# Second-half layer norm: the first sequence's ln1 normalization moved from ScalarE to VectorE, with new chunk start offsets in the stage schedule

A Trainium2 kernel in raw Bass, reviewed for correctness before it was run.

## The reference

~~~python
import numpy as np
import jax
import jax.numpy as jnp
def _softmax(x, axis=-1):
    return jax.nn.softmax(x, axis=axis)
def _gelu(x):
    return jax.nn.gelu(x, approximate=True)
def _silu(x):
    return jax.nn.silu(x)
def _sigmoid(x):
    return jax.nn.sigmoid(x)
def _layernorm(x, axis=-1, eps=1e-05):
    m = jnp.mean(x, axis=axis, keepdims=True)
    v = jnp.var(x, axis=axis, keepdims=True)
    return (x - m) / jnp.sqrt(v + eps)
def _scatter_add(tgt, idx, src, axis=0):
    return tgt.at[idx].add(src)
def _segment_sum(src, seg, n):
    return jax.ops.segment_sum(src, seg, n)
kernel_name = 'mk_seq_postln_d1_jaxref_r8_c66989'
def setup_inputs(seed: int=0):
    np.random.seed(seed)
    _w = jnp.asarray
    def _L0_attn_setup():
        import jax, jax.numpy as jnp
        import numpy as np
        D_MODEL = 128
        N_HEADS = 16
        D_HEAD = D_MODEL // N_HEADS
        M_SLOPE = 0.5
        BATCH = 2
        SEQ = 256
        def _alibi_bias(n_heads, seq_len, m, dtype):
            slopes = m ** jnp.arange(n_heads, dtype=dtype)
            pos = jnp.arange(seq_len, dtype=dtype)
            dist = jnp.abs(pos[:, None] - pos[None, :])
            return -dist[None, :, :] * slopes[:, None, None]
        key = jax.random.key(seed)
        k1, k2, k3 = jax.random.split(key, 3)
        x = jax.random.normal(k1, (BATCH, SEQ, D_MODEL), dtype=jnp.float32)
        qkv_w = jax.random.normal(k2, (3 * D_MODEL, D_MODEL), dtype=jnp.float32) * (1.0 / np.sqrt(D_MODEL))
        qkv_b = jnp.zeros((3 * D_MODEL,), dtype=jnp.float32)
        out_w = jax.random.normal(k3, (D_MODEL, D_MODEL), dtype=jnp.float32) * (1.0 / np.sqrt(D_MODEL))
        out_b = jnp.zeros((D_MODEL,), dtype=jnp.float32)
        return {'x': x, 'qkv_w': qkv_w, 'qkv_b': qkv_b, 'out_w': out_w, 'out_b': out_b}
    _L0_attn_in = _L0_attn_setup()
    def _L0_ffn_setup():
        import jax, jax.numpy as jnp
        import numpy as np
        S_LEN, BATCH, HIDDEN = (256, 2, 128)
        N_HEADS, N_KV = (16, 8)
        N_EXP, TOP_K, CAP_F = (8, 2, 1.25)
        FFN = 512
        HEAD_DIM = HIDDEN // N_HEADS
        Q_PER_KV = N_HEADS // N_KV
        EPS = 1e-05
        NEG = -1000000000.0
        def _ln(x, w, b):
            mu = jnp.mean(x, -1, keepdims=True)
            var = jnp.var(x, -1, keepdims=True)
            return (x - mu) * jax.lax.rsqrt(var + EPS) * w + b
        def _forward(hidden_states, ln1_weight, ln1_bias, ln2_weight, ln2_bias, qkv_weight, proj_weight, router_weight, moe_w1, moe_w2):
            S, B, H = hidden_states.shape
            ln1 = _ln(hidden_states, ln1_weight, ln1_bias)
            qkv = (ln1 @ qkv_weight.T).reshape(S, B, N_KV, (Q_PER_KV + 2) * HEAD_DIM)
            q_dim = Q_PER_KV * HEAD_DIM
            q = qkv[..., :q_dim].reshape(S, B, N_HEADS, HEAD_DIM)
            k = jnp.repeat(qkv[..., q_dim:q_dim + HEAD_DIM], Q_PER_KV, axis=2)
            v = jnp.repeat(qkv[..., q_dim + HEAD_DIM:], Q_PER_KV, axis=2)
            scores = jnp.einsum('sbhd,tbhd->bhst', q, k) / jnp.sqrt(jnp.float32(HEAD_DIM))
            causal = jnp.tril(jnp.ones((S, S), bool))
            attn = jax.nn.softmax(jnp.where(causal[None, None], scores, NEG), axis=-1)
            attn_out = jnp.einsum('bhst,tbhd->sbhd', attn, v).reshape(S, B, H)
            hidden_after_attn = hidden_states + attn_out @ proj_weight.T
            x = _ln(hidden_after_attn, ln2_weight, ln2_bias).reshape(-1, H)
            N = S * B
            probs = jax.nn.softmax(x.astype(jnp.float32) @ router_weight, axis=-1)
            top_p, top_i = jax.lax.top_k(probs, TOP_K)
            top_p = top_p / jnp.sum(top_p, -1, keepdims=True)
            flat_exp = top_i.reshape(-1)
            order = jnp.argsort(flat_exp)
            sorted_exp = flat_exp[order]
            counts = jnp.bincount(sorted_exp, length=N_EXP)
            offsets = jnp.concatenate([jnp.zeros((1,), counts.dtype), jnp.cumsum(counts)])
            within = jnp.arange(N * TOP_K) - offsets[sorted_exp]
            cap = int(np.ceil(N * TOP_K / N_EXP * CAP_F))
            keep = within < cap
            slot = jnp.where(keep, sorted_exp * cap + within, N_EXP * cap)
            tok_id = order // TOP_K
            padded_tokens = jnp.zeros((N_EXP * cap + 1, H), x.dtype).at[slot].set(x[tok_id])[:-1]
            padded_probs = jnp.zeros((N_EXP * cap + 1,), jnp.float32).at[slot].set(top_p.reshape(-1)[order])[:-1]
            padded_ids = jnp.zeros((N_EXP * cap + 1,), jnp.int32).at[slot].set(tok_id.astype(jnp.int32))[:-1]
            exp_in = padded_tokens.reshape(N_EXP, cap, H)
            act = jax.nn.gelu(jnp.einsum('ech,ehf->ecf', exp_in, moe_w1), approximate=False)
            exp_out = jnp.einsum('ecf,efh->ech', act, moe_w2).reshape(N_EXP * cap, H)
            weighted = exp_out * padded_probs[:, None].astype(exp_out.dtype)
            moe = jnp.zeros((N, H), exp_out.dtype).at[padded_ids].add(weighted)
            return hidden_after_attn + moe.reshape(S, B, H)
        ks = jax.random.split(jax.random.key(seed), 6)
        qkv_out = N_KV * (Q_PER_KV + 2) * HEAD_DIM
        sc = 0.02
        return {'hidden_states': jax.random.normal(ks[0], (S_LEN, BATCH, HIDDEN), jnp.float32), 'ln1_weight': jnp.ones((HIDDEN,), jnp.float32), 'ln1_bias': jnp.zeros((HIDDEN,), jnp.float32), 'ln2_weight': jnp.ones((HIDDEN,), jnp.float32), 'ln2_bias': jnp.zeros((HIDDEN,), jnp.float32), 'qkv_weight': jax.random.normal(ks[1], (qkv_out, HIDDEN), jnp.float32) * sc, 'proj_weight': jax.random.normal(ks[2], (HIDDEN, HIDDEN), jnp.float32) * sc, 'router_weight': jax.random.normal(ks[3], (HIDDEN, N_EXP), jnp.float32) * sc, 'moe_w1': jax.random.normal(ks[4], (N_EXP, HIDDEN, FFN), jnp.float32) * sc, 'moe_w2': jax.random.normal(ks[5], (N_EXP, FFN, HIDDEN), jnp.float32) * sc}
    _L0_ffn_in = _L0_ffn_setup()
    _d = {'L0_attn_x': _L0_attn_in['x'], 'L0_attn_qkv_w': _L0_attn_in['qkv_w'], 'L0_attn_qkv_b': _L0_attn_in['qkv_b'], 'L0_attn_out_w': _L0_attn_in['out_w'], 'L0_attn_out_b': _L0_attn_in['out_b'], 'L0_ffn_ln1_weight': _L0_ffn_in['ln1_weight'], 'L0_ffn_ln1_bias': _L0_ffn_in['ln1_bias'], 'L0_ffn_ln2_weight': _L0_ffn_in['ln2_weight'], 'L0_ffn_ln2_bias': _L0_ffn_in['ln2_bias'], 'L0_ffn_qkv_weight': _L0_ffn_in['qkv_weight'], 'L0_ffn_proj_weight': _L0_ffn_in['proj_weight'], 'L0_ffn_router_weight': _L0_ffn_in['router_weight'], 'L0_ffn_moe_w1': _L0_ffn_in['moe_w1'], 'L0_ffn_moe_w2': _L0_ffn_in['moe_w2']}
    _x0 = _d['L0_attn_x']
    _d['L0_attn_x'] = jax.random.normal(jax.random.fold_in(jax.random.key(seed), 1), (2, 1024, 128), dtype=_x0.dtype)
    del _x0
    return _d
def reference(L0_attn_x, L0_attn_qkv_w, L0_attn_qkv_b, L0_attn_out_w, L0_attn_out_b, L0_ffn_ln1_weight, L0_ffn_ln1_bias, L0_ffn_ln2_weight, L0_ffn_ln2_bias, L0_ffn_qkv_weight, L0_ffn_proj_weight, L0_ffn_router_weight, L0_ffn_moe_w1, L0_ffn_moe_w2):
    def _L0_attn_ref(x, qkv_w, qkv_b, out_w, out_b):
        import jax, jax.numpy as jnp
        import numpy as np
        D_MODEL = 128
        N_HEADS = 16
        D_HEAD = D_MODEL // N_HEADS
        M_SLOPE = 0.5
        BATCH = 2
        SEQ = 256
        def _alibi_bias(n_heads, seq_len, m, dtype):
            slopes = m ** jnp.arange(n_heads, dtype=dtype)
            pos = jnp.arange(seq_len, dtype=dtype)
            dist = jnp.abs(pos[:, None] - pos[None, :])
            return -dist[None, :, :] * slopes[:, None, None]
        batch, seq_len, d_model = x.shape
        qkv = x @ qkv_w.T + qkv_b
        qkv = qkv.reshape(batch, seq_len, N_HEADS, 3 * D_HEAD).transpose(0, 2, 1, 3)
        q, k, v = jnp.split(qkv, 3, axis=-1)
        scale = jnp.sqrt(jnp.asarray(D_HEAD, dtype=x.dtype))
        scores = jnp.einsum('bhid,bhjd->bhij', q, k) / scale
        scores = scores + _alibi_bias(N_HEADS, seq_len, M_SLOPE, x.dtype)[None]
        attn = jax.nn.softmax(scores, axis=-1)
        out = jnp.einsum('bhij,bhjd->bhid', attn, v)
        out = out.transpose(0, 2, 1, 3).reshape(batch, seq_len, d_model)
        return out @ out_w.T + out_b
    def _L0_ffn_ref(hidden_states, ln1_weight, ln1_bias, ln2_weight, ln2_bias, qkv_weight, proj_weight, router_weight, moe_w1, moe_w2):
        import jax, jax.numpy as jnp
        import numpy as np
        S_LEN, BATCH, HIDDEN = (256, 2, 128)
        N_HEADS, N_KV = (16, 8)
        N_EXP, TOP_K, CAP_F = (8, 2, 1.25)
        FFN = 512
        HEAD_DIM = HIDDEN // N_HEADS
        Q_PER_KV = N_HEADS // N_KV
        EPS = 1e-05
        NEG = -1000000000.0
        def _ln(x, w, b):
            mu = jnp.mean(x, -1, keepdims=True)
            var = jnp.var(x, -1, keepdims=True)
            return (x - mu) * jax.lax.rsqrt(var + EPS) * w + b
        def _forward(hidden_states, ln1_weight, ln1_bias, ln2_weight, ln2_bias, qkv_weight, proj_weight, router_weight, moe_w1, moe_w2):
            S, B, H = hidden_states.shape
            ln1 = _ln(hidden_states, ln1_weight, ln1_bias)
            qkv = (ln1 @ qkv_weight.T).reshape(S, B, N_KV, (Q_PER_KV + 2) * HEAD_DIM)
            q_dim = Q_PER_KV * HEAD_DIM
            q = qkv[..., :q_dim].reshape(S, B, N_HEADS, HEAD_DIM)
            k = jnp.repeat(qkv[..., q_dim:q_dim + HEAD_DIM], Q_PER_KV, axis=2)
            v = jnp.repeat(qkv[..., q_dim + HEAD_DIM:], Q_PER_KV, axis=2)
            scores = jnp.einsum('sbhd,tbhd->bhst', q, k) / jnp.sqrt(jnp.float32(HEAD_DIM))
            causal = jnp.tril(jnp.ones((S, S), bool))
            attn = jax.nn.softmax(jnp.where(causal[None, None], scores, NEG), axis=-1)
            attn_out = jnp.einsum('bhst,tbhd->sbhd', attn, v).reshape(S, B, H)
            hidden_after_attn = hidden_states + attn_out @ proj_weight.T
            x = _ln(hidden_after_attn, ln2_weight, ln2_bias).reshape(-1, H)
            N = S * B
            probs = jax.nn.softmax(x.astype(jnp.float32) @ router_weight, axis=-1)
            top_p, top_i = jax.lax.top_k(probs, TOP_K)
            top_p = top_p / jnp.sum(top_p, -1, keepdims=True)
            flat_exp = top_i.reshape(-1)
            order = jnp.argsort(flat_exp)
            sorted_exp = flat_exp[order]
            counts = jnp.bincount(sorted_exp, length=N_EXP)
            offsets = jnp.concatenate([jnp.zeros((1,), counts.dtype), jnp.cumsum(counts)])
            within = jnp.arange(N * TOP_K) - offsets[sorted_exp]
            cap = int(np.ceil(N * TOP_K / N_EXP * CAP_F))
            keep = within < cap
            slot = jnp.where(keep, sorted_exp * cap + within, N_EXP * cap)
            tok_id = order // TOP_K
            padded_tokens = jnp.zeros((N_EXP * cap + 1, H), x.dtype).at[slot].set(x[tok_id])[:-1]
            padded_probs = jnp.zeros((N_EXP * cap + 1,), jnp.float32).at[slot].set(top_p.reshape(-1)[order])[:-1]
            padded_ids = jnp.zeros((N_EXP * cap + 1,), jnp.int32).at[slot].set(tok_id.astype(jnp.int32))[:-1]
            exp_in = padded_tokens.reshape(N_EXP, cap, H)
            act = jax.nn.gelu(jnp.einsum('ech,ehf->ecf', exp_in, moe_w1), approximate=False)
            exp_out = jnp.einsum('ecf,efh->ech', act, moe_w2).reshape(N_EXP * cap, H)
            weighted = exp_out * padded_probs[:, None].astype(exp_out.dtype)
            moe = jnp.zeros((N, H), exp_out.dtype).at[padded_ids].add(weighted)
            return hidden_after_attn + moe.reshape(S, B, H)
        return _forward(hidden_states, ln1_weight, ln1_bias, ln2_weight, ln2_bias, qkv_weight, proj_weight, router_weight, moe_w1, moe_w2)
    x = L0_attn_x
    x = _layernorm(x + _L0_attn_ref(x, L0_attn_qkv_w, L0_attn_qkv_b, L0_attn_out_w, L0_attn_out_b), axis=-1)
    x = _layernorm(x + _L0_ffn_ref(x, L0_ffn_ln1_weight, L0_ffn_ln1_bias, L0_ffn_ln2_weight, L0_ffn_ln2_bias, L0_ffn_qkv_weight, L0_ffn_proj_weight, L0_ffn_router_weight, L0_ffn_moe_w1, L0_ffn_moe_w2), axis=-1)
    return x
_drawn_inputs = setup_inputs
def setup_inputs(seed=0):
    import zlib
    import numpy as np
    out = dict(_drawn_inputs(seed))
    spreads = {'L0_attn_qkv_b': (0.0, 0.1),
     'L0_attn_out_b': (0.0, 0.1),
     'L0_ffn_ln1_weight': (1.0, 0.6),
     'L0_ffn_ln1_bias': (0.0, 0.8),
     'L0_ffn_ln2_weight': (1.0, 0.6),
     'L0_ffn_ln2_bias': (0.0, 0.8)}
    factors = {'L0_ffn_router_weight': 3.366, 'L0_ffn_moe_w1': 2.905, 'L0_ffn_moe_w2': 2.873}
    for name, (base, spread) in spreads.items():
        noise = np.random.default_rng([zlib.crc32(name.encode()), seed]).standard_normal(out[name].shape)
        drawn = base * np.exp(spread * noise) if base else spread * noise
        out[name] = jnp.asarray(drawn.astype(out[name].dtype))
    for name, factor in factors.items():
        out[name] = (out[name] * factor).astype(out[name].dtype)
    return out
~~~

## The kernel before

This version passed the check below.

Parts that the change does not touch are left out, as marked.

~~~python
from contextlib import ExitStack
import concourse.bass as bass
from concourse import mybir
F32 = mybir.dt.float32
BF16 = mybir.dt.bfloat16
U32 = mybir.dt.uint32
I32 = mybir.dt.int32
ALU = mybir.AluOpType
ACT = mybir.ActivationFunctionType
AX = mybir.AxisListType
P = 128
S = 2
N = 1024
D = 128
H = 16
DH = D // H
NB = N // P
NT = S * NB
UNITS = S * H
HALF = N // 2
QUARTER = N // 4
LAG = 2
SCALE = float(DH) ** -0.5
PARTS = 3
PRODUCTS = PARTS * PARTS * DH
ROW_ALIBI = PRODUCTS
ROW_MAX = ROW_ALIBI + 3 * NB
K_MAX = ROW_MAX
K_EXP = ROW_MAX + PARTS
SLOTS = 4
LOADS = 8
def attention_and_prep(nc, t, keep):
    with ExitStack() as ctx:
        def sb(name, shape, dt=F32):
            return ctx.enter_context(nc.sbuf_tensor(name, shape, dt))
        def sem(name):
            return ctx.enter_context(nc.semaphore(name))
        ps = ctx.enter_context(nc.psum_tensor("ps", [P, 8, 512], F32))
# ... lines 39 to 91 left out
        TURNS = (UNITS - 4) // SLOTS
# ... lines 93 to 209 left out
        def _(pool):
# ... lines 211 to 226 left out
            def split_max(m, slot):
# ... lines 228 to 230 left out
                if not (isinstance(m, int) and m < 2):
                    pool.wait_ge(max_saved, 16 * m - 16)
                pool.tensor_tensor(out[:, 0, :], src, no_bits[:], ALU.add).then_inc(split, 1)
                pool.wait_ge(split, 3 * m + 1)
                pool.tensor_tensor(rst, src, out[:, 0, :], ALU.subtract).then_inc(split, 1)
                pool.wait_ge(split, 3 * m + 2)
                pool.tensor_tensor(out[:, 1, :], rst, no_bits[:], ALU.add).then_inc(split, 1)
                pool.wait_ge(split, 3 * m + 3)
                pool.tensor_tensor(out[:, 2, :], rst, out[:, 1, :], ALU.subtract).then_inc(max_split, 1)
            pool.wait_ge(v_kept, NT // 4)
            copy_v(0, 0)
# ... lines 242 to 367 left out
        def _(act):
# ... lines 369 to 375 left out
            for y in range(8):
# ... lines 377 to 381 left out
                act.activation(proj[:, b, :], ps[:, 5 + y % 3, :], ACT.Identity,
                               bias=(bias_q_scaled[:, 0:1] if c == 0 else bias_qk[:, 1:2]),
                               scale=(SCALE if c == 0 else 1.0)).then_inc(qf_ready, 1)
                act.wait_ge(qf_ready, y + 1)
                if y >= 4:
# ... lines 387 to 402 left out
            def body(m, slot):
                for j in range(NB):
                    act.wait_ge(s_full, m * NB + (j + 1))
                    if not (first(m) and j < 4):
                        act.wait_ge(pv_done, NB * m + (j - 3))
                    act.activation(probs[:, j % 4, :], ps_s[j % 2].rearrange("p a n -> p (a n)"),
                                   ACT.Exp).then_inc(p_ready, 1)
                    if j == 1 and not first(m):
                        keep_out(m - 1)
                    if j == 2 and has_next(m, 1):
                        keep_max(m + 1, (slot + 1) % 4)
            each_unit(act, body)
            keep_out(UNITS - 1)
        @block.vector
        def _(dve):
# ... lines 418 to 424 left out
            for c in range(2):
                dve.tensor_tensor(bias_spread[:, c, :].rearrange("p (h d) -> p h d", h=H), bias_all[:, :, c, :],
                                  ident[:].rearrange("p (h d) -> p h d", h=H), ALU.mult).then_inc(bias_chain, 1)
            dve.wait_ge(bias_chain, 2)
            dve.tensor_reduce(bias_qk[:], bias_spread[:], AX.X, ALU.add).then_inc(bq_ready, 1)
            dve.wait_ge(bq_ready, 1)
            dve.tensor_scalar(bias_q_scaled[:], bias_qk[:, 0:1], SCALE, None, ALU.mult).then_inc(bq_ready, 1)
            dve.wait_ge(v_ones, 1)
            for g in range(2, 4):
                dve.wait_ge(x_turned, g + 1)
                dve.tensor_copy(x_t[:, g * 512:(g + 1) * 512], ps[:, 1 + g, :]).then_inc(x_kept[g // 2], 1)
            def third_part(y):
                dve.wait_ge(q2_ready, y + 1)
                dve.wait_ge(r1_ready, y + 1)
                dve.tensor_tensor(parts[:, y % 4, 2, :], rest[:, y % 2, :], parts[:, y % 4, 1, :],
                                  ALU.subtract).then_inc(q3_ready, 1)
            for y in range(8):
                b = y % 2
                dve.wait_ge(q1_ready, y + 1)
                if y >= 2:
                    dve.wait_ge(q3_ready, y - 1)
                dve.tensor_tensor(rest[:, b, :], proj[:, b, :], parts[:, y % 4, 0, :], ALU.subtract).then_inc(r1_ready, 1)
                if y >= 1:
                    third_part(y - 1)
                if y % 2 == 1:
# ... lines 450 to 452 left out
                    for a in range(4):
                        last = dve.tensor_tensor(
                            v_all[:, s * H:(s + 1) * H, blk + a, 0:DH],
                            ps[:, 1 + gv, a * P:(a + 1) * P].rearrange("p (h d) -> p h d", h=H),
                            bias_all[:, :, 2, :], ALU.add)
                    last.then_inc(v_kept, 1)
            third_part(7)
            dve.wait_ge(late_turned, 1)
# ... lines 461 to 471 left out
            def join_max(m, slot):
                dve.wait_ge(mx_used, 16 * m + 16)
                if not (isinstance(m, int) and m < 2):
                    dve.wait_ge(maxt_full, m - 1)
                dve.tensor_reduce(row_max[:, slot % 2, :], max_half[:, slot % 2, :, :], AX.X,
                                  ALU.max).then_inc(max_done, 1)
            def keep_tokens(m):
                v = ps_c[:, 0:P].rearrange("p (b c r) -> p b c r", b=2, c=4)
                dve.wait_ge(tok_full, m + 1)
                if not first(m):
                    dve.wait_ge(tok_kept, m)
                dve.reciprocal(recip[:], v[:, :, :, DH]).then_inc(recip_done, 1)
                dve.wait_ge(recip_done, m + 1)
                out = head_out[:, :, bass.ds(m, 1), :].rearrange("p (c b) o d -> p b c (o d)", b=2)
                dve.tensor_tensor(out, v[:, :, :, 0:DH], recip[:].unsqueeze(3).broadcast_to([P, 2, 4, DH]),
                                  ALU.mult).then_inc(tok_kept, 1)
            for m in range(2):
                for g in range(16):
                    reduce_bank(m, m, g)
                join_max(m, m)
            def body(m, slot):
                if has_next(m, 2):
                    dve.wait_ge(max_done, m + 1)
                for g in range(16):
                    if has_next(m, 2):
                        reduce_bank(m + 2, (slot + 2) % 4, g)
                    if g == 11 and not first(m):
                        keep_tokens(m - 1)
                if has_next(m, 2):
                    join_max(m + 2, (slot + 2) % 4)
            each_unit(dve, body)
            keep_tokens(UNITS - 1)
EXPERTS = 8
TOP = 2
CAP = 640
CT = CAP // P
F = 512
FT = F // P
KV = 8
QKV = 256
TC = 4
CHUNKS = NT // TC
PER_S = CHUNKS // S
TS = NT // S
EPS = 1e-5
XW = D + 2
TO = D
WEIGHT = D + 1
LATE_DMAS = 9 + 4 + EXPERTS + TOP * NT // 8
(TURN_HEADS, PROJECT, ROOT0, NORM0, ROOT1, NORM1, KEEP_L, QKV_KEPT, MIX, PROJECT2, ROOT2, NORM2,
 LOGITS, EXP_LOGITS, ROUTE) = range(15)
STAGES = ROUTE + 1
STARTS = (0, 0, 1, 2)
def each_stage(run):
    for step in range(STAGES + max(STARTS)):
        for c in range(CHUNKS):
            if 0 <= step - STARTS[c] < STAGES:
                run(step - STARTS[c], c)
def late_buffers(sb):
    return {
        "wo_nat": sb("wo_nat", [P, D]), "wq_nat": sb("wq_nat", [P, 2, D]), "wp_nat": sb("wp_nat", [P, D]),
        "wo_t": sb("wo_t", [D, D]), "wq_t": sb("wq_t", [D, QKV]), "wp_t": sb("wp_t", [D, D]),
        "wv_t": sb("wv_t", [D, D]),
        "out_b": sb("out_b_row", [P, D]),
        "router": sb("router", [D, EXPERTS]),
        "ln": sb("ln_columns", [D, 4]),
        "before": sb("before", [P, P], BF16),
        "expert_rank": sb("expert_rank", [P, TS * EXPERTS]),
        "expert_base": sb("expert_base", [P, TS * EXPERTS]),
        "to_row": sb("to_row", [P, TOP, NT]),
        "ones": sb("ones", [P, P], BF16),
        "eps": sb("eps", [P, 1]),
        "zeros": sb("zeros", [P, 8 * D]),
        "blank": sb("blank", [P, CT, XW]),
        "w1": [sb(f"w1_{u}", [D, F]) for u in range(2)],
        "w2": [sb(f"w2_{u}", [P, FT, D]) for u in range(2)],
    }
def second_half(nc, t, keep):
    with ExitStack() as ctx:
        def sb(name, shape, dt=F32):
            return ctx.enter_context(nc.sbuf_tensor(name, shape, dt))
        def sem(name):
            return ctx.enter_context(nc.semaphore(name))
        ps = ctx.enter_context(nc.psum_tensor("ps2", [P, 8, 512], F32))
        x_tok, ident, head_out = keep["x_tok"], keep["ident"], keep["head_out"]
        wo_t, wq_t, wp_t, router, ln = (keep[k] for k in ("wo_t", "wq_t", "wp_t", "router", "ln"))
        before, ones, eps, w1, w2 = (keep[k] for k in ("before", "ones", "eps", "w1", "w2"))
        turned = sb("turned", [P, CHUNKS, TC * P])
        x1 = sb("x1", [P, NT, D])
        l1 = sb("l1", [P, NT, D])
        qkv = sb("qkv", [P, NT, QKV])
        att = sb("att", [P, NT, D])
        hid = sb("hid", [P, NT, D])
        base = sb("base", [P, NT, D])
        row_of = [sb(f"row_of{k}", [P, NT, XW]) for k in range(TOP)]
        stats = sb("stats", [P, NT, 6])
        mv = [sb(f"mv{i}", [P, NT, 2]) for i in range(4)]
        std = [sb(f"std{i}", [P, NT]) for i in range(4)]
        rstd = [sb(f"rstd{i}", [P, NT]) for i in range(4)]
        shift = [sb(f"shift{i}", [P, NT]) for i in range(4)]
        prod = sb("prod", [P, TC, 2, D])
        mix = sb("mix", [P, TC, 2, D])
        sc = [sb(f"sc{c}", [P, TC, 2, H]) for c in range(PER_S)]
        sc_max = sb("sc_max", [P, TC, H])
        sc_e = [sb(f"sc_e{c}", [P, TC, 2, H]) for c in range(PER_S)]
        sc_sum = sb("sc_sum", [P, TC, H])
        sc_p = sb("sc_p", [P, TC, 2, H])
# ... lines 579 to 590 left out
        fits = sb("fits", [P, TS * EXPERTS])
        slot_of = sb("slot_of", [P, PER_S, TC * EXPERTS])
        picked = sb("picked", [P, TOP, TS * EXPERTS])
        slot_f = sb("slot_f", [P, TOP * TS])
# ... lines 595 to 606 left out
        a_ready, a_summed = sem("a_ready"), sem("a_summed")
        var_ready, std_ready, scale_ready = ([sem(f"{n}{i}") for i in range(4)]
                                             for n in ("var_ready", "std_ready", "scale_ready"))
        x1_ready, l1_ready = sem("x1_ready"), sem("l1_ready")
        l_turned, l_kept = sem("l_turned"), sem("l_kept")
        qkv_ready, qkv_kept = sem("qkv_ready2"), sem("qkv_kept")
# ... lines 613 to 628 left out
        E_ = EXPERTS
        block = ctx.enter_context(nc.Block())
        def tiles(c):
            return range(TC * c, TC * (c + 1))
        def chunk(c):
            return slice(TC * c, TC * (c + 1))
        def each_expert(eng, body):
# ... lines 636 to 644 left out
        def _(sp):
# ... lines 646 to 667 left out
            for g in range(CHUNKS):
                sp.wait_ge(normed, g + 1)
                s, blk = TC * g // NB, TC * g % NB
                sp.dma_start(t["out"][s, blk * P:(blk + TC) * P, :].rearrange("(a p) d -> p a d", p=P),
                             base[:, chunk(g), :]).then_inc(written, 16)
            sp.wait_ge(written, 16 * CHUNKS)
        @block.gpsimd
        def _(pool):
            for k in range(TOP):
                pool.tensor_copy(row_of[k][:, :, TO], keep["to_row"][:, k, :]).then_inc(rows_ready, 1)
            def run(stage, c):
                s = c // PER_S
                if stage == LOGITS:
                    pool.wait_ge(x2_ready, c + 1)
                    pool.tensor_copy(row_of[1][:, chunk(c), 0:D], row_of[0][:, chunk(c), 0:D]).then_inc(rows_ready, 1)
                if stage == ROUTE and c % PER_S == PER_S - 1:
                    pool.wait_ge(rows_ready, TOP + c + 1)
# ... lines 685 to 692 left out
            for c in range(CHUNKS):
                pool.wait_ge(hid_ready, c + 1)
                pool.tensor_tensor(base[:, chunk(c), :], hid[:, chunk(c), :], x1[:, chunk(c), :],
                                   ALU.add).then_inc(base_ready, 1)
            def body(e, u):
# ... lines 698 to 706 left out
        def _(pe):
            def run(stage, c):
                s = c // PER_S
                if stage == TURN_HEADS:
                    for j, a in enumerate(tiles(c)):
                        mm = pe.transpose(ps[:, c, j * P:(j + 1) * P],
                                          head_out[:, a % NB, s * H:(s + 1) * H, :], ident[:])
                    mm.then_inc(heads_turned, 1)
                if stage == PROJECT:
# ... lines 716 to 719 left out
                    mm.then_inc(a_ready, 1)
                if stage == NORM1:
                    pe.wait_ge(l1_ready, c + 1)
                    for j, a in enumerate(tiles(c)):
                        mm = pe.transpose(ps[:, c, j * P:(j + 1) * P], l1[:, a, :], ident[:])
                    mm.then_inc(l_turned, 1)
                if stage == KEEP_L:
                    pe.wait_ge(l_kept, c + 1)
                    pe.wait_ge(a_summed, c + 1)
                    for j in range(TC):
                        bank = 4 + c if j < 2 else c
                        mm = pe.matmul(ps[:, bank, (j % 2) * QKV:(j % 2 + 1) * QKV], turned[:, c, j * P:(j + 1) * P],
                                       wq_t[:], start=True, stop=True)
                        if j % 2 == 1:
                            mm.then_inc(qkv_ready, 1)
                if stage == MIX:
                    pe.wait_ge(qkv_kept, 2 * c + 2)
                    if s == 0:
                        mm = pe.matmul(ps[:, 4 + c, :], keep["wv_t"][:], turned[:, c, :], start=True, stop=True)
                    else:
                        pe.wait_ge(att1_ready, c % PER_S + 1)
                        for j, a in enumerate(tiles(c)):
                            mm = pe.transpose(ps[:, 4 + c, j * P:(j + 1) * P], att[:, a, :], ident[:])
                    mm.then_inc(att_turned, 1)
# ... lines 744 to 749 left out
                if stage == NORM2:
                    pe.wait_ge(x2_ready, c + 1)
                    for j, a in enumerate(tiles(c)):
                        mm = pe.transpose(ps[:, 4 + c, j * P:(j + 1) * P], row_of[0][:, a, 0:D], ident[:])
                    mm.then_inc(x2_turned, 1)
# ... lines 755 to 761 left out
                if stage == ROUTE:
                    pe.wait_ge(hot_ready, s + 1)
                    out = ps[:, 4 + c, 0:TC * EXPERTS]
                    pe.matmul(out, before[:], hot_any[:, chunk(c), :].rearrange("p a e -> p (a e)"),
                              start=True, stop=False)
                    for a in range(TC * c + TC - 1):
# ... lines 768 to 773 left out
            def turn_x(e, u):
                pe.wait_ge(x_loaded[u], (e // 2 + 1) * 16 if isinstance(e, int) else (e - u) * 8 + 16)
                if not (isinstance(e, int) and e < 1):
                    pe.wait_ge(e_kept, e)
                for a in range(CT):
                    mm = pe.transpose(ps[:, a // 4, (a % 4) * P:(a % 4 + 1) * P], x_in[u][:, a, 0:D], ident[:])
                mm.then_inc(e_turned, 1)
            def up(e, u):
                pe.wait_ge(e_kept, e + 1)
                if not (isinstance(e, int) and e < 2):
                    pe.wait_ge(w_loaded[u], e // 2 * 32 if isinstance(e, int) else (e - u) * 16)
                for f in range(FT):
                    if not (isinstance(e, int) and e == 0 and f < 2):
                        pe.wait_ge(h_kept, e * FT + (f - 1))
                    for h in range(2):
                        mm = pe.matmul(ps[:, 2 + 2 * (f % 2) + h, 0:CAP // 2], w1[u][:, f * P:(f + 1) * P],
                                       x_in_t[u][:, h * CAP // 2:(h + 1) * CAP // 2], start=True, stop=True)
                    mm.then_inc(h_full, 1)
            def down(e, u):
                if not (isinstance(e, int) and e < 1):
                    pe.wait_ge(y_kept, e)
                for f in range(FT):
                    pe.wait_ge(h_kept, e * FT + (f + 1))
                    for a in range(CT):
                        mm = pe.matmul(ps[:, 6 + a // 4, (a % 4) * P:(a % 4 + 1) * P],
                                       act_t[u][:, f, a * P:(a + 1) * P], w2[u][:, f, :],
                                       start=(f == 0 and a % 4 == 0), stop=(f == FT - 1 and a in (3, CT - 1)))
                mm.then_inc(y_full, 1)
            pe.wait_ge(slots_ready, S)
            turn_x(0, 0)
            up(0, 0)
            def body(e, u):
                if has(e, 1):
                    turn_x(e + 1, 1 - u)
                down(e, u)
                if has(e, 1):
                    up(e + 1, 1 - u)
            each_expert(pe, body)
        @block.scalar
        def _(act):
            def root(i, c):
                act.wait_ge(var_ready[i], c + 1)
                act.activation(std[i][:, chunk(c)], mv[i][:, chunk(c), 1], ACT.Sqrt,
                               bias=eps[:, 0:1]).then_inc(std_ready[i], 1)
            def normalize(i, out, src, c, ready):
                act.wait_ge(scale_ready[i], c + 1)
                for a in tiles(c):
                    last = act.activation(out[:, a, 0:D], src[:, a, :], ACT.Identity,
                                          bias=shift[i][:, a:a + 1], scale=rstd[i][:, a:a + 1])
                last.then_inc(ready, 1)
            def run(stage, c):
                s = c // PER_S
                if stage == TURN_HEADS:
                    act.wait_ge(heads_turned, c + 1)
                    act.copy(turned[:, c, :], ps[:, c, :]).then_inc(heads_kept, 1)
                if stage == ROOT0:
                    root(0, c)
                if stage == ROOT1:
                    root(1, c)
                if stage == NORM1:
                    normalize(1, l1, x1, c, l1_ready)
                if stage == KEEP_L:
                    act.wait_ge(l_turned, c + 1)
                    act.wait_ge(a_ready, c + 1)
                    act.activation(turned[:, c, :], ps[:, c, :], ACT.Identity,
                                   bias=ln[:, 1:2], scale=ln[:, 0:1]).then_inc(l_kept, 1)
                if stage == QKV_KEPT:
                    for h in range(2):
                        act.wait_ge(qkv_ready, 2 * c + h + 1)
                        act.copy(qkv[:, TC * c + 2 * h:TC * c + 2 * h + 2, :].rearrange("p b n -> p (b n)"),
                                 ps[:, 4 + c if h == 0 else c, :]).then_inc(qkv_kept, 1)
                if stage == MIX and s == 1:
                    act.wait_ge(sc_ready, c % PER_S + 1)
                    act.activation(sc_e[c % PER_S][:], sc[c % PER_S][:], ACT.Exp, scale=SCALE).then_inc(sc_exp, 1)
                if stage == PROJECT2:
                    act.wait_ge(att_turned, c + 1)
                    act.copy(turned[:, c, :], ps[:, 4 + c, :]).then_inc(att_kept, 1)
                if stage == ROOT2:
                    root(2, c)
                if stage == NORM2:
                    normalize(2, row_of[0], hid, c, x2_ready)
                if stage == LOGITS:
                    act.wait_ge(x2_turned, c + 1)
                    act.wait_ge(p_ready, c + 1)
                    act.activation(turned[:, c, :], ps[:, 4 + c, :], ACT.Identity,
                                   bias=ln[:, 3:4], scale=ln[:, 2:3]).then_inc(x2_kept, 1)
                if stage == EXP_LOGITS and c % PER_S == PER_S - 1:
                    act.wait_ge(logit_less_max, s + 1)
                    act.activation(lexp[:, TS * s:TS * (s + 1), :], logit[:, TS * s:TS * (s + 1), :],
                                   ACT.Exp).then_inc(exp_ready, 1)
            each_stage(run)
            def body(e, u):
                for f in range(FT):
                    act.wait_ge(h_full, e * FT + (f + 1))
                    if not (isinstance(e, int) and e < 2) and f == 0:
                        act.wait_ge(y_full, e - 1)
                    act.activation(act_t[u][:, f, :].rearrange("p (h n) -> p h n", h=2),
                                   ps[:, 2 + 2 * (f % 2):4 + 2 * (f % 2), 0:CAP // 2],
                                   ACT.Gelu).then_inc(h_kept, 1)
            body(0, 0)
            body(1, 1)
            with act.Fori(0, (E_ - 2) // 2) as turn:
                for u in range(2):
                    body(turn * 2 + (2 + u), u)
            act.activation(scratch[:], eps[:], ACT.Sqrt)
            for c in range(CHUNKS + 1):
                if c < CHUNKS:
                    root(3, c)
                if c > 0:
                    normalize(3, base, base, c - 1, normed)
        @block.vector
        def _(dve):
            n = [0]
            def done(ins):
                n[0] += 1
                ins.then_inc(chain, 1)
                dve.wait_ge(chain, n[0])
            def norm_stats(i, src, c):
                for a in tiles(c):
                    last = dve.bn_stats(stats[:, a, :], src[:, a, :])
                done(last)
                for a in tiles(c):
                    last = dve.bn_aggr(mv[i][:, a, :], stats[:, a, :])
                last.then_inc(var_ready[i], 1)
            def scale_and_shift(i, c):
                dve.wait_ge(std_ready[i], c + 1)
                done(dve.reciprocal(rstd[i][:, chunk(c)], std[i][:, chunk(c)]))
                dve.scalar_tensor_tensor(out=shift[i][:, chunk(c)], in0=mv[i][:, chunk(c), 0], scalar=-1.0,
                                         in1=rstd[i][:, chunk(c)], op0=ALU.mult,
                                         op1=ALU.mult).then_inc(scale_ready[i], 1)
            def heads(first_tile, lo):
                return qkv[:, first_tile:first_tile + TC, :].rearrange("p b (g c) -> p b g c", g=KV)[:, :, :, lo:lo + DH]
            def query_head(a, pos, r):
                return a[:, :, pos, :].rearrange("p b (g r d) -> p b r g d", g=KV, r=2)[:, :, r]
            def score(c):
                dve.wait_ge(qkv_kept, 2 * c + 2)
                if c % PER_S:
                    dve.wait_ge(sc_ready, c % PER_S)
                for pos in range(2):
                    for r in range(2):
                        last = dve.tensor_tensor(query_head(prod, pos, r), heads(TC * c, DH * r),
                                                 heads(TC * c - TS * (1 - pos), 16), ALU.mult)
                done(last)
                s_ = sc[c % PER_S]
                done(dve.tensor_reduce(s_[:].rearrange("p b t h -> p (b t h)"),
                                       prod[:].rearrange("p b t (h d) -> p (b t h) d", h=H), AX.X, ALU.add))
                done(dve.tensor_tensor(sc_max[:], s_[:, :, 0, :], s_[:, :, 1, :], ALU.max))
                dve.tensor_tensor(s_[:], s_[:], sc_max[:].unsqueeze(2).broadcast_to([P, TC, 2, H]),
                                  ALU.subtract).then_inc(sc_ready, 1)
            def mix_values(c):
                e_ = sc_e[c % PER_S]
                dve.wait_ge(sc_exp, c % PER_S + 1)
                done(dve.tensor_tensor(sc_sum[:], e_[:, :, 0, :], e_[:, :, 1, :], ALU.add))
                done(dve.reciprocal(sc_sum[:], sc_sum[:]))
                done(dve.tensor_tensor(sc_p[:], e_[:], sc_sum[:].unsqueeze(2).broadcast_to([P, TC, 2, H]), ALU.mult))
                for pos in range(2):
                    for r in range(2):
                        p_ = sc_p[:, :, pos, :].rearrange("p b (g r) -> p b r g", g=KV)[:, :, r]
                        last = dve.tensor_tensor(query_head(mix, pos, r), heads(TC * c - TS * (1 - pos), 24),
                                                 p_.unsqueeze(3).broadcast_to([P, TC, KV, DH]), ALU.mult)
                done(last)
                dve.tensor_tensor(att[:, chunk(c), :], mix[:, :, 0, :], mix[:, :, 1, :],
                                  ALU.add).then_inc(att1_ready, 1)
                dve.wait_ge(att1_ready, c % PER_S + 1)
            def less_max(s):
                dve.wait_ge(logit_ready, PER_S * (s + 1))
                mine = slice(TS * s, TS * (s + 1))
                lg = ps[:, PER_S * s:PER_S * (s + 1), 0:TC * EXPERTS].rearrange("p c (a e) -> p c a e", e=EXPERTS)
                mx = lmax[:, mine].rearrange("p (c a) -> p c a", a=TC)
                done(dve.tensor_reduce(mx, lg, AX.X, ALU.max))
                dve.tensor_tensor(logit[:, mine, :].rearrange("p (c a) e -> p c a e", a=TC), lg,
                                  mx.unsqueeze(3).broadcast_to([P, PER_S, TC, EXPERTS]),
                                  ALU.subtract).then_inc(logit_less_max, 1)
            def route(s):
                mine = slice(TS * s, TS * (s + 1))
                bc = lambda a: a[:].unsqueeze(2).broadcast_to([P, TS, EXPERTS])
                e_ = lexp[:, mine, :]
                dve.wait_ge(exp_ready, s + 1)
                done(dve.tensor_reduce(lsum[:], e_, AX.X, ALU.add))
                done(dve.reciprocal(lsum[:], lsum[:]))
                done(dve.tensor_tensor(lprob[:], e_, bc(lsum), ALU.mult))
                order = keep["expert_rank"][:].rearrange("p (a e) -> p a e", e=EXPERTS)
                left = lprob
                for k in range(TOP):
                    done(dve.tensor_reduce(top[k][:], left[:], AX.X, ALU.max))
                    done(dve.tensor_tensor(cand[:], left[:], bc(top[k]), ALU.is_equal))
                    done(dve.tensor_tensor(cand[:], cand[:], order, ALU.mult))
                    done(dve.tensor_reduce(best[:], cand[:], AX.X, ALU.max))
                    done(dve.tensor_tensor(hot[k][:], order, bc(best), ALU.is_equal))
                    if k == 0:
                        done(dve.scalar_tensor_tensor(out=rest[:], in0=hot[0][:], scalar=-2.0, in1=lprob[:],
                                                      op0=ALU.mult, op1=ALU.add))
                        left = rest
                dve.tensor_tensor(hot_any[:, mine, :], hot[0][:], hot[1][:], ALU.add).then_inc(hot_ready, 1)
                done(dve.tensor_tensor(top_sum[:], top[0][:], top[1][:], ALU.add))
                done(dve.reciprocal(top_sum[:], top_sum[:]))
                for k in range(TOP):
                    dve.tensor_tensor(row_of[k][:, mine, WEIGHT], top[k][:], top_sum[:], ALU.mult)
                dve.wait_ge(rank_ready, PER_S * (s + 1))
                rank = ps[:, 4 + PER_S * s:4 + PER_S * (s + 1), 0:TC * EXPERTS]
                done(dve.tensor_tensor(slot_of[:], rank, keep["expert_base"][:].rearrange(
                    "p (c n) -> p c n", c=PER_S), ALU.add))
                done(dve.scalar_tensor_tensor(out=fits[:].rearrange("p (c n) -> p c n", c=PER_S), in0=rank, scalar=float(CAP), in1=slot_of[:],
                                              op0=ALU.is_lt, op1=ALU.mult))
                done(dve.tensor_tensor(picked[:], hots[:], fits[:].unsqueeze(1).broadcast_to(
                    [P, TOP, TS * EXPERTS]), ALU.mult))
                done(dve.tensor_reduce(slot_f[:], picked[:].rearrange("p k (a e) -> p (k a) e", e=EXPERTS),
                                       AX.X, ALU.add))
                dve.tensor_scalar(slot_u[s][:].rearrange("p k a -> p (k a)"), slot_f[:], float(EXPERTS * CAP), None,
                                  ALU.add).then_inc(slots_ready, 1)
                dve.wait_ge(slots_ready, s + 1)
            def run(stage, c):
                s = c // PER_S
                if stage == PROJECT:
                    dve.wait_ge(a_ready, c + 1)
                    dve.tensor_tensor(hid[:, chunk(c), :].rearrange("p a d -> p (a d)"),
                                      x_tok[:, chunk(c), :].rearrange("p a d -> p (a d)"),
                                      ps[:, 4 + c, :], ALU.add).then_inc(a_summed, 1)
                    dve.wait_ge(a_summed, c + 1)
                    norm_stats(0, hid, c)
                if stage == NORM0:
                    dve.wait_ge(std_ready[0], c + 1)
                    done(dve.reciprocal(rstd[0][:, chunk(c)], std[0][:, chunk(c)]))
                    for a in tiles(c):
                        last = dve.tensor_scalar(x1[:, a, :], hid[:, a, :], mv[0][:, a, 0:1], rstd[0][:, a:a + 1],
                                                 ALU.subtract, ALU.mult)
                    last.then_inc(x1_ready, 1)
                    dve.wait_ge(x1_ready, c + 1)
                    norm_stats(1, x1, c)
                if stage == ROOT1:
                    scale_and_shift(1, c)
                if stage == QKV_KEPT and s == 1:
                    score(c)
                if stage == MIX and s == 1:
                    mix_values(c)
                if stage == PROJECT2:
                    dve.wait_ge(p_ready, c + 1)
                    dve.tensor_tensor(hid[:, chunk(c), :].rearrange("p a d -> p (a d)"),
                                      x1[:, chunk(c), :].rearrange("p a d -> p (a d)"),
                                      ps[:, c, :], ALU.add).then_inc(hid_ready, 1)
                    dve.wait_ge(hid_ready, c + 1)
                    norm_stats(2, hid, c)
                if stage == ROOT2:
                    scale_and_shift(2, c)
                if stage == EXP_LOGITS and c % PER_S == PER_S - 1:
                    less_max(s)
                if stage == ROUTE and c % PER_S == PER_S - 1:
                    route(s)
            each_stage(run)
            def keep_x(e, u):
                dve.wait_ge(e_turned, e + 1)
                if not (isinstance(e, int) and e < 2):
                    dve.wait_ge(h_full, e * FT - FT)
                    dve.wait_ge(y_kept, e - 1)
                dve.tensor_copy(columns[u][:], x_in[u][:, :, TO:XW])
                dve.tensor_scalar(x_in_t[u][:], ps[:, 0:2, :].rearrange("p a n -> p (a n)")[:, 0:CAP],
                                  ln[:, 2:3], ln[:, 3:4], ALU.mult, ALU.add).then_inc(e_kept, 1)
            def keep_y(e, u):
                dve.wait_ge(y_full, e + 1)
                if not (isinstance(e, int) and e < 2):
                    dve.wait_ge(y_sent[u], (e - u) * (16 * CT // 2))
                dve.wait_ge(e_kept, e + 1)
                dve.tensor_copy(y_to[u][:], columns[u][:, :, 0])
                for a in range(CT):
                    last = dve.tensor_scalar(y_out[u][:, a, :], ps[:, 6 + a // 4, (a % 4) * P:(a % 4 + 1) * P],
                                             columns[u][:, a, 1:2], None, ALU.mult)
                last.then_inc(y_kept, 1)
            keep_x(0, 0)
            keep_x(1, 1)
# ... lines 1043 to 1053 left out
            for c in range(CHUNKS + 1):
                if c < CHUNKS:
                    dve.wait_ge(fetched[c], 16)
                    for k in range(TOP):
                        done(dve.tensor_tensor(base[:, chunk(c), :], base[:, chunk(c), :],
                                               got[:, chunk(c), k * D:(k + 1) * D], ALU.add))
                    norm_stats(3, base, c)
                if c > 0:
                    scale_and_shift(3, c - 1)
def constants():
# ... lines 1064 to 1082 left out
    return {
# ... lines 1084 to 1091 left out
        "c_experts": np.stack([np.tile(EXPERTS - experts_, TS),
                               np.tile(CAP * experts_ - EXPERTS * CAP, TS)]).astype(np.float32),
# ... lines 1094 to 1096 left out
def program(nc, t):
    t["qk_dram"] = nc.dram_tensor("qk_dram", [2, PARTS, S, H * DH, N], BF16).ap()
    t["max_dram"] = nc.dram_tensor("max_dram", [2, PARTS, N], BF16).ap()
    t["xd"] = nc.dram_tensor("xd", [EXPERTS * CAP, XW], F32).ap()
    t["yt"] = nc.dram_tensor("yt", [TOP * NT * P, D], F32).ap()
    with ExitStack() as ctx:
        def sb(name, shape, dt=F32):
            return ctx.enter_context(nc.sbuf_tensor(name, shape, dt))
# ... lines 1105 to 1108 left out
NAMES = {
# ... lines 1110 to 1114 left out
def kernel(**inputs):
# ... lines 1116 to 1121 left out
    for short, value in {**named, **constants()}.items():
        a = _np.ascontiguousarray(value)
        arrays[f"in_{short}"] = a
        ap = nc.dram_tensor(f"in_{short}", a.shape, mybir.dt.from_np(a.dtype), kind="ExternalInput").ap()
        t[short] = ap.bitcast(BF16) if a.dtype == _np.uint16 else ap
    t["out"] = nc.dram_tensor("out_0", [S, N, D], F32, kind="ExternalOutput").ap()
    program(nc, t)
    return _run(nc, [arrays], core_ids=[0]).results[0]["out_0"]
~~~

## The change

The change balances ScalarE against VectorE in the stages that run after attention. For chunks 0 and 1 (`s == 0`) VectorE applies ln1 directly, as `(x - mean) * rstd`, through a new `normalize` helper that also serves NORM0. ScalarE keeps the scale-and-shift form for chunks 2 and 3, and its `scale_ready[1]` target is renumbered because only those two chunks increment that semaphore now. `STARTS` becomes `(0, 1, 1, 2)`, so chunk 1 runs one step behind chunk 0 and the engines interleave more evenly.

~~~diff
--- before.py
+++ after.py
@@ -520,9 +520,9 @@
 LATE_DMAS = 9 + 4 + EXPERTS + TOP * NT // 8
 (TURN_HEADS, PROJECT, ROOT0, NORM0, ROOT1, NORM1, KEEP_L, QKV_KEPT, MIX, PROJECT2, ROOT2, NORM2,
  LOGITS, EXP_LOGITS, ROUTE) = range(15)
 STAGES = ROUTE + 1
-STARTS = (0, 0, 1, 2)
+STARTS = (0, 1, 1, 2)
 def each_stage(run):
     for step in range(STAGES + max(STARTS)):
         for c in range(CHUNKS):
             if 0 <= step - STARTS[c] < STAGES:
@@ -815,9 +815,9 @@
                 act.wait_ge(var_ready[i], c + 1)
                 act.activation(std[i][:, chunk(c)], mv[i][:, chunk(c), 1], ACT.Sqrt,
                                bias=eps[:, 0:1]).then_inc(std_ready[i], 1)
             def normalize(i, out, src, c, ready):
-                act.wait_ge(scale_ready[i], c + 1)
+                act.wait_ge(scale_ready[i], c + 1 if i != 1 else c % PER_S + 1)
                 for a in tiles(c):
                     last = act.activation(out[:, a, 0:D], src[:, a, :], ACT.Identity,
                                           bias=shift[i][:, a:a + 1], scale=rstd[i][:, a:a + 1])
                 last.then_inc(ready, 1)
@@ -829,10 +829,8 @@
                 if stage == ROOT0:
                     root(0, c)
                 if stage == ROOT1:
                     root(1, c)
-                if stage == NORM1:
-                    normalize(1, l1, x1, c, l1_ready)
                 if stage == KEEP_L:
                     act.wait_ge(l_turned, c + 1)
                     act.wait_ge(a_ready, c + 1)
                     act.activation(turned[:, c, :], ps[:, c, :], ACT.Identity,
@@ -847,8 +845,10 @@
                     act.activation(sc_e[c % PER_S][:], sc[c % PER_S][:], ACT.Exp, scale=SCALE).then_inc(sc_exp, 1)
                 if stage == PROJECT2:
                     act.wait_ge(att_turned, c + 1)
                     act.copy(turned[:, c, :], ps[:, 4 + c, :]).then_inc(att_kept, 1)
+                if stage == NORM1 and s == 1:
+                    normalize(1, l1, x1, c, l1_ready)
                 if stage == ROOT2:
                     root(2, c)
                 if stage == NORM2:
                     normalize(2, row_of[0], hid, c, x2_ready)
@@ -894,8 +894,15 @@
                 done(last)
                 for a in tiles(c):
                     last = dve.bn_aggr(mv[i][:, a, :], stats[:, a, :])
                 last.then_inc(var_ready[i], 1)
+            def normalize(i, out, src, c, ready):
+                dve.wait_ge(std_ready[i], c + 1)
+                done(dve.reciprocal(rstd[i][:, chunk(c)], std[i][:, chunk(c)]))
+                for a in tiles(c):
+                    last = dve.tensor_scalar(out[:, a, :], src[:, a, :], mv[i][:, a, 0:1], rstd[i][:, a:a + 1],
+                                             ALU.subtract, ALU.mult)
+                last.then_inc(ready, 1)
             def scale_and_shift(i, c):
                 dve.wait_ge(std_ready[i], c + 1)
                 done(dve.reciprocal(rstd[i][:, chunk(c)], std[i][:, chunk(c)]))
                 dve.scalar_tensor_tensor(out=shift[i][:, chunk(c)], in0=mv[i][:, chunk(c), 0], scalar=-1.0,
@@ -991,17 +998,14 @@
                                       ps[:, 4 + c, :], ALU.add).then_inc(a_summed, 1)
                     dve.wait_ge(a_summed, c + 1)
                     norm_stats(0, hid, c)
                 if stage == NORM0:
-                    dve.wait_ge(std_ready[0], c + 1)
-                    done(dve.reciprocal(rstd[0][:, chunk(c)], std[0][:, chunk(c)]))
-                    for a in tiles(c):
-                        last = dve.tensor_scalar(x1[:, a, :], hid[:, a, :], mv[0][:, a, 0:1], rstd[0][:, a:a + 1],
-                                                 ALU.subtract, ALU.mult)
-                    last.then_inc(x1_ready, 1)
+                    normalize(0, x1, hid, c, x1_ready)
                     dve.wait_ge(x1_ready, c + 1)
                     norm_stats(1, x1, c)
-                if stage == ROOT1:
+                if stage == NORM1 and s == 0:
+                    normalize(1, l1, x1, c, l1_ready)
+                if stage == ROOT1 and s == 1:
                     scale_and_shift(1, c)
                 if stage == QKV_KEPT and s == 1:
                     score(c)
                 if stage == MIX and s == 1:
~~~

## The check

The check is the build for the chip, then a run in the instruction-level simulator with its race detector on. The run must end, and the outputs must be finite and agree with the reference within bounds. The ways it can end:

A. it passes
B. a data race: two accesses to the same memory (SBUF, PSUM or DRAM) that nothing orders, a PSUM bank conflict among them
C. a semaphore race: a wait that different increments can meet, or an increment or clear that is not ordered with a wait and can change what the wait sees
D. deadlock or hang: instructions wait on each other for ever, whether the build finds the cycle, the simulator stops, or the run times out
E. NaN or inf turns up in an output or on the way
F. wrong values: finite, but they differ from the reference by more than the check allows
G. a read of memory that was never written or still holds another tile's data, or an access out of bounds
H. the build refuses the kernel: no space, an operand or instruction that the hardware rules do not allow, or a check of the builder such as low-precision accumulation
I. the chip stops the program with an error

## The review, before the run

There are four chunks and `PER_S` is 2. Chunks 0 and 1 have `s == 0`, chunks 2 and 3 have `s == 1`. With the new `STARTS`, NORM1 (stage 5) falls at step 5 for c0, step 6 for c1 and c2, and step 7 for c3.

**`l1_ready` (least trust).** Only ScalarE raised it before, in chunk order. VectorE now raises it for c0 and c1, and ScalarE for c2 and c3. TensorE still waits by count, `pe.wait_ge(l1_ready, c + 1)`, and then transposes `l1[:, a, :]`.

VectorE's program order around it:
- Step 5: `normalize(1, l1, x1, 0, l1_ready)`, then `scale_and_shift(1, 2)`, which raises `scale_ready[1]` to 1, then NORM0 and `norm_stats` for c3.
- Step 6: `normalize(1, l1, x1, 1, l1_ready)`, then `scale_and_shift(1, 3)`.

ScalarE at step 6 runs KEEP_L for c0 and then `normalize(1, l1, x1, 2, l1_ready)`. These are the waits that precede the c2 increment:
- `scale_ready[1] >= 1` is met at VectorE step 5, before c1's normalization in program order.
- `l_turned >= 1` needs only c0's transposes, hence only `l1_ready >= 1`.
- `a_ready >= 1` and the earlier `var_ready[1] >= 3` are both older than step 6.

None of them follows VectorE's c1 normalization. In the other direction, that normalization waits only for `std_ready[1] >= 2`, which ScalarE raises at step 5. The c1 and c2 increments are therefore unordered.

TensorE's wait for c1 is `l1_ready >= 2`. It can be met by c0 + c1, or by c0 + c2. In the second case TensorE transposes `l1` tiles 4 to 7 while VectorE has not finished, or not started, writing them.

The window is real. VectorE still has a reciprocal, four `tensor_scalar`, four `bn_stats` and four `bn_aggr` for c3 before it reaches c1. ScalarE needs only one 512-wide activation and four 128-wide ones.

With the old `STARTS`, c0 and c1 would both have been normalized at step 5, ahead of `scale_and_shift(1, 2)`. The `scale_ready[1]` wait would then have ordered the increments. Separating c0 from c1 removes that ordering. One semaphore per producing engine would make it unnecessary.

The c0 wait is safe, because the c2 increment follows c0's through `scale_ready[1]`. The c3 increment is also ordered, because `scale_and_shift(1, 3)` follows c1's normalization.

**Checked and found safe**
- `scale_ready[1]`: two increments (c2, c3) against targets 1 and 2 from `c % PER_S + 1`. The other norms keep `c + 1`.
- `shift[1]` for c0 and c1 is no longer written, and nothing reads it.
- VectorE `normalize`: `mv` is ordered by `var_ready` to `std_ready`, the reciprocal is closed by `done`, and `x1` by `x1_ready`.
- The other visible stage counters are raised by one engine, and `STARTS` never decreases, so their increments stay in chunk order.
- PSUM: each chunk owns banks `c` and `4 + c`. `less_max(0)` reads banks 0 and 1 after `logit_ready >= 2`.
- Deadlock: TensorE's ROUTE for c0 at step 14 waits for `hot_ready` from VectorE step 15. That needs c1's logits from step 13 and ScalarE's exp at step 14, neither behind the blocked wait. `route(0)` then waits for `rank_ready` 2; TensorE supplies it after c3's LOGITS, which needs only ScalarE's step 14.
- Pool's ROUTE for c1 now follows LOGITS for c3. It waits for `x2_ready` 4, which does not depend on that ROUTE.
- Numerics: `(x - mean) * rstd` equals the scale-and-shift form up to rounding. Shapes match the existing NORM0 code.

The likeliest report is the ambiguous `l1_ready >= 2` wait. The same flaw could surface instead as a data race on `l1`.

Chances: A 5%, B 15%, C 72%, D 2%, E 2%, F 1%, G 2%, H 1%, I 0%.

Forecast: C

## The result

The version failed with a semaphore race.

~~~text
SemaphoreRace: PE (I-3281) waits for semaphore $175 l1_ready >= 2, which can be met by Activation (I-3792) (incremented it to 2) and also by DVE (I-4114) (incremented it to 3): on hardware the wait may pass after either.
~~~

## The repair

A later version passed the same check. Against the failing version:

~~~diff
--- before.py
+++ after.py
@@ -515,19 +515,19 @@
 TS = NT // S
 EPS = 1e-5
 XW = D + 2
 TO = D
 WEIGHT = D + 1
 LATE_DMAS = 9 + 4 + EXPERTS + TOP * NT // 8
 (TURN_HEADS, PROJECT, ROOT0, NORM0, ROOT1, NORM1, KEEP_L, QKV_KEPT, MIX, PROJECT2, ROOT2, NORM2,
  LOGITS, EXP_LOGITS, ROUTE) = range(15)
 STAGES = ROUTE + 1
-STARTS = (0, 1, 1, 2)
+STARTS = (0, 0, 1, 1)
 def each_stage(run):
     for step in range(STAGES + max(STARTS)):
         for c in range(CHUNKS):
             if 0 <= step - STARTS[c] < STAGES:
                 run(step - STARTS[c], c)
 def late_buffers(sb):
     return {
         "wo_nat": sb("wo_nat", [P, D]), "wq_nat": sb("wq_nat", [P, 2, D]), "wp_nat": sb("wp_nat", [P, D]),
         "wo_t": sb("wo_t", [D, D]), "wq_t": sb("wq_t", [D, QKV]), "wp_t": sb("wp_t", [D, D]),
~~~

## Why

**The fault.** `l1_ready` is one counter that two engines raise after the change. VectorE raises it for chunks 0 and 1 through `if stage == NORM1 and s == 0:`, and ScalarE for chunks 2 and 3 through `if stage == NORM1 and s == 1:`. TensorE still reads it by chunk number, `pe.wait_ge(l1_ready, c + 1)`. Target 2 is therefore meant to say that `l1` of chunk 1 is written.

With `STARTS = (0, 1, 1, 2)`, NORM1 (stage 5) falls at steps 5, 6, 6 and 7.

VectorE's program order is:
- Step 5: `normalize(1, l1, x1, c, l1_ready)` for c0, then `scale_and_shift(1, c)` for c2, then NORM0 and `norm_stats` for c3.
- Step 6: the normalization of c1.

ScalarE at step 6 runs KEEP_L for c0, then the normalization of c2. Its wait `act.wait_ge(scale_ready[i], c + 1 if i != 1 else c % PER_S + 1)` has target 1 there. VectorE meets it at step 5, before c1. The other waits on ScalarE's path need only `l_turned` for c0 and older increments. Nothing places c1's increment before c2's.

**The message.** Only c1 gives the target 2, so the PE wait is chunk 1's. The Activation increment to 2 must be c2's, because c3's needs `scale_ready[1] >= 2`, which VectorE raises after c1. The DVE increment to 3 is then c1's. In the simulated order, ScalarE's increment for chunk 2 brought the counter to the target meant for chunk 1.

**The repair.** It is one line, `STARTS = (0, 0, 1, 1)`. The second entry, 1 to 0, removes the fault. VectorE's step 5 now normalizes c0, normalizes c1, and only then runs `scale_and_shift(1, c)` for c2. ScalarE's first `l1_ready` increment waits for `scale_ready[1] >= 1`, which now follows c1's increment in VectorE's order. `scale_and_shift` also passes `done(dve.reciprocal(...))`, a completion wait on a later VectorE instruction, before it raises `scale_ready`.

The order of increments is thereby fixed as c0, c1, c2, c3, and a count of 2 can only mean c0 and c1. This cures the fault: chunk 1's data is written before the wait can pass. It does not merely silence the check.

The fourth entry, 2 to 1, has no part in it. It moves c3's `scale_and_shift` to step 5, still behind c1 and c2. By the same argument the old `(0, 0, 1, 2)` with the new split of NORM1 would also be ordered (not run). One semaphore per producing engine, with each wait renumbered to match, would remove the dependence on how the two engines interleave (not run).

**Not settled.** The run stopped at the semaphore report. Nothing shows what a data-race report or the output would have said. The reason for the move of c3 is not shown either.

## On a chip

It can do harm when ScalarE's increment for chunk 2 lands before VectorE's for chunk 1: TensorE may then transpose `l1` tiles 4 to 7 before VectorE has written them all, and the wrong values would go through `turned` into chunk 1's queries, keys and values. This rests on the code and on the Trainium skill's "Trainium Architecture — The Big Picture", which says the engines run in parallel and synchronize only through semaphores. How often the timing falls that way on a chip is not shown.

## The review in hindsight

The review forecast C and named the wait that the tool reported. The deciding step was to write out VectorE's program order by step and then list every wait ahead of ScalarE's c2 increment: "None of them follows VectorE's c1 normalization." From that came the two ways to reach 2, c0 + c1 or c0 + c2, which are the two increments in the message.

It also found the cause in the schedule rather than only in the shared counter. "Separating c0 from c1 removes that ordering" is what the repair undoes by starting c0 and c1 together again. Its own suggestion, one semaphore per producing engine, is a different remedy and was not run.

The estimate of the window, ScalarE's five activations against VectorE's work on c3, fits the report that Activation incremented first. No real flaw shows in the part that decided the forecast.

## What to carry to other kernels

When work that raises a counting semaphore is split between two engines, list every increment in order and find the wait that forces each one after the one before; program order alone no longer does it. If the order comes only indirectly, through another semaphore such as `scale_ready[1]`, check it again for every change of the schedule, because a shift of one step can move the producer of that other semaphore ahead of the increment it used to follow.
